# A change to a kernel

A Trainium2 kernel in raw Bass. Each change is traced through the code before it is run; then its result is given, and at the end why.

## The kernel

This version passes the check below. Parts that the changes do not touch are left out, as marked.

~~~python
from contextlib import ExitStack
import concourse.bass as bass
from concourse import mybir
F32 = mybir.dt.float32
I32 = mybir.dt.int32
I16 = mybir.dt.int16
U8 = mybir.dt.uint8
F8 = mybir.dt.float8e4
BF16 = mybir.dt.bfloat16
ALU = mybir.AluOpType
ACT = mybir.ActivationFunctionType
AX = mybir.AxisListType
def gnn_two_layers(nc, x, src, dst, ea3, ea64, wk_d, root_d, gamma0, beta0,
                   w1_d, b1_d, w2_d, b2_d, gamma1, beta1, out):
    P = 128
    N, C = x.shape
    E = src.shape[0]
    NK = wk_d.shape[0]
    HID = w1_d.shape[1]
    D = ea3.shape[1]
    SLOTS = 4
    CH = 8
    T = -(-E // (P * CH * SLOTS)) * CH * SLOTS
    NCH = T // CH
    AHEAD = SLOTS
    STEP = 2
    IDXS = STEP * CH
    GATHERED = CH // 2 * 16
    LEAD_TRIPS = 4
    WIN = 12
    KIN = NK + 1
    ZW = KIN * WIN
    RW = CH * WIN
    NR = -(-(N + WIN) // RW)
    NPAD = NR * RW
    PN = 125
    NT = N // PN
    TPB = 7
    NB = -(-NT // TPB)
    NQ = -(-NT // 4)
    FULL = E // P
    REST = E - FULL * P
    BLK = -(-T // P)
    LASTROWS = FULL - (BLK - 1) * P
    TB = T - (BLK - 1) * P
    GROUP = 2
    GWIN = 20
    PAIRS = NT * GWIN
    G = T // GROUP
    GPC = CH // GROUP
    NA = -(-(N + GWIN) // 4) * 4
    MB = 2
    KEPT = 2 * MB
    AB = 4 * PN
    NAB = -(-N // AB)
    SPLIT = 3
    OVER_AT = 2
    HIGH_BITS = -0x0F0F0F10
    COUNT_SCALE = 512.0
    NOWHERE = -8192.0
    MAGIC = 12582912.0
    EPS = 1e-5
# ... lines 63 to 65 left out
    with ctx:
        def sb(name, shape, dt=F32):
            return ctx.enter_context(nc.sbuf_tensor(name, shape, dt))
        def sem(name):
            return ctx.enter_context(nc.semaphore(name))
# ... lines 71 to 73 left out
        dst_col = sb("dst_col", [P, T])
        rel = sb("rel", [P, T + STEP * CH])
        comb = sb("comb", [P, T + STEP * CH])
        srcp = sb("srcp", [P, T + STEP * CH])
        missed_row = sb("missed_row", [P, 1])
        missed_any = sb("missed_any", [1, 2], I32)
        base_f = sb("base_f", [1, T + 1])
        base = sb("base", [1, T], I32)
        turn = sb("turn", [1, G], I32)
        basis = sb("basis", [P, T + STEP * CH, KIN])
        place = adj[:, :, :].rearrange("p t w -> p (t w)").bitcast(F32)
        sizes = [BLK * P * D, BLK * P, BLK * P, D * T * 2, T * 4, T, T, T, T, T, T,
                 BLK * P, BLK * P]
        ends = [sum(sizes[:n + 1]) for n in range(len(sizes))]
        lead = NT * NA // 4 - ends[-1]
        (ea3_rows, src_rows_f, dst_rows_f, w_lohi, w_pair, real, missed, missed2, srcf, srcj, steps_bad,
         src_rows, dst_rows) = (
            place[:, lead + e - n:lead + e] for n, e in zip(sizes, ends))
        ea3_rows = ea3_rows.rearrange("p (b e d) -> p b e d", b=BLK, e=P)
        src_rows_f = src_rows_f.rearrange("p (b e) -> p b e", b=BLK)
        dst_rows_f = dst_rows_f.rearrange("p (b e) -> p b e", b=BLK)
        src_rows = src_rows.bitcast(I32).rearrange("p (b e) -> p b e", b=BLK)
        dst_rows = dst_rows.bitcast(I32).rearrange("p (b e) -> p b e", b=BLK)
        w_lohi = w_lohi.rearrange("p (d t s) -> p d t s", d=D, s=2)
        w_pair = w_pair.rearrange("p (t s) -> p t s", s=4)
# ... lines 99 to 103 left out
        agg = sb("agg", [P, 2, NPAD])
        x_nm = sb("x_nm", [PN, NT + 2, C])
        u = sb("u", [P, N])
        hid = rows[:, :, :, :].rearrange("p s t c -> p (s t c)")[:, 0:N]
        xroot = u[0:PN, 0:(NT + 1) * C].rearrange("p (t c) -> p t c", c=C)
        xt = u[0:C, (NT + 1) * C:(NT + 1) * C + PN]
        x_now = sb("x_now", [PN, C])
        zero = sb("zero", [P, 1])
        ident = sb("ident", [P, P])
        ones = sb("ones", [P, P])
        iota_i = pair[:, 0, 0:2, :].rearrange("p t w -> p (t w)").bitcast(I32)
        iota_h = sb("iota_h", [P, PAIRS], I16)
        iota_f = sb("iota_f", [P, PN])
# ... lines 117 to 151 left out
        x1_dram = nc.dram_tensor("x1_scratch", (N, C), F32).ap()
        ps = ctx.enter_context(nc.psum_tensor("ps", [P, 8, 512], F32))
# ... lines 154 to 159 left out
        x_loaded, weights_loaded, vecs_loaded = sem("x_loaded"), sem("weights_loaded"), sem("vecs_loaded")
        pool_step = sem("pool_step")
        ident_ready, iota_ready, ones_ready = sem("ident_ready"), sem("iota_ready"), sem("ones_ready")
        src_f_ready, dst_f_ready = sem("src_f_ready"), sem("dst_f_ready")
        src_turned, dst_turned, ea3_turned = sem("src_turned"), sem("dst_turned"), sem("ea3_turned")
        src_col_ready, dst_col_ready, basis_in = sem("src_col_ready"), sem("dst_col_ready"), sem("basis_in")
        base_ready = sem("base_ready")
        base_spread, missed_ready, missed_summed, flag_ready = (
            sem("base_spread"), sem("missed_ready"), sem("missed_summed"), sem("flag_ready"))
        over_ready, over_summed, over_flag_ready = sem("over_ready"), sem("over_summed"), sem("over_flag_ready")
        xt_turned, xt_ready, xroot_done, xroot_ready = (
            sem("xt_turned"), sem("xt_ready"), sem("xroot_done"), sem("xroot_ready"))
        idx_ready, idx_loaded = sem("idx_ready"), sem("idx_loaded")
# ... lines 173 to 216 left out
        def upper_halves(a):
            lead = [slice(None)] * (len(a.shape) - 1)
            return a.bitcast(BF16)[(*lead, slice(1, None, 2))]
        def node_major(a):
            return a.rearrange("(t p) c -> p t c", p=PN)
        def bank_tiles(layer, b):
            if layer == 0:
                return range(max(0, NT - (NB - b) * TPB), NT - (NB - 1 - b) * TPB)
            return range(b * TPB, min((b + 1) * TPB, NT))
        def tiles_of(a, layer, b):
            ts = bank_tiles(layer, b)
            return a[:, ts[0]:ts[-1] + 1, :]
        def nodes_of(v, layer, b):
            ts = bank_tiles(layer, b)
            return v[:, ts[0]:ts[-1] + 1]
# ... lines 232 to 234 left out
        def _(sp):
            sp.wait_ge(pads_set, 3)
            def load_rows(tile, d, loaded, per):
                lead = (BLK - 1) * P * P
                view = d if per == 1 else d.rearrange("e d -> (e d)")
                sp.dma_start(tile[:, 0:BLK - 1], view[0:lead * per].rearrange(
                    "(b r k) -> r b k", b=BLK - 1, r=P)).then_inc(loaded, 16)
                sp.dma_start(tile[0:LASTROWS, BLK - 1], view[lead * per:FULL * P * per].rearrange(
                    "(r k) -> r k", r=LASTROWS)).then_inc(loaded, 16)
                sp.dma_start(tile[LASTROWS:LASTROWS + 1, BLK - 1, 0:REST * per],
                             view[FULL * P * per:E * per].rearrange("(r k) -> r k", r=1)).then_inc(loaded, 16)
# ... lines 246 to 258 left out
            def load_ea(c, s):
                sp.wait_ge(z_done, c * 2 + 2)
                sp.dma_start(rows[:, s, :, C:P], ea64_full[:, bass.ds(c * CH, CH), :]).then_inc(ea_loaded[s], 16)
# ... lines 262 to 287 left out
        def _(pool):
            nc.gpsimd.memset(ident[:, :], 0.0).then_inc(pool_step, 1)
            nc.gpsimd.iota(iota_i[:, :], pattern=[[1, PAIRS]], base=0, channel_multiplier=0).then_inc(iota_ready, 1)
            pool.wait_ge(pool_step, 1)
            nc.gpsimd.affine_select(out=ident[:, :], in_=ident[:, :], compare_op=ALU.not_equal, fill=1.0,
                                    base=0, pattern=[[-1, P]], channel_multiplier=1).then_inc(ident_ready, 1)
            def gather_chunk(i, s, in_step):
                c = i * SLOTS + s
# ... lines 296 to 300 left out
                for t in range(CH):
# ... lines 302 to 305 left out
                    pool.indirect_dma_start(
                        rows[:, s, t, 0:C], None, x,
                        bass.IndirectOffsetOnAxis(ap=idx[:, s * CH + t:s * CH + t + 1], axis=0)).then_inc(gathered[s][t // (CH // 2)], 16)
            for s in range(SLOTS):
                gather_chunk(0, s, in_step=False)
# ... lines 311 to 316 left out
            def gather_again(of, layer):
                with pool.Fori(0, T) as t:
                    pool.wait_ge(fb_idx_ready[layer], t + 1)
                    pool.wait_ge(fb_added[layer], t * NR + 1)
                    pool.sem_inc(begun, 1)
                    pool.indirect_dma_start(
                        rows[:, 0, 0, 0:C], None, of,
                        bass.IndirectOffsetOnAxis(ap=fb_idx[:, 0:1], axis=0)).then_inc(fb_fetched[layer], 16)
            pool.wait_ge(flag_ready, 1)
            flag = pool.value_load(missed_any[0:1, 0:1], min_val=0, max_val=1 << 30)
            with pool.If(flag > 0):
# ... lines 328 to 335 left out
        def _(pe):
            pe.wait_ge(ident_ready, 1)
            def turn_rows(dstp, rows_of, turned):
                for b in range(BLK):
                    n = P if b < BLK - 1 else TB
                    last = nc.tensor.transpose(dstp[:, b * P:b * P + n], rows_of(b)[0:n, :], ident[0:n, 0:n])
                last.then_inc(turned, 1)
# ... lines 343 to 347 left out
            pe.wait_ge(src_col_ready, 1)
            pe.wait_ge(base_ready, 1)
            nc.tensor.matmul(ps[:, 6, 0:T], ones[0:1, :], base_f[0:1, 0:T], start=True, stop=True)
            nc.tensor.matmul(ps[:, 4, 0:T], ones[0:1, :], base_f[0:1, 1:T + 1],
                             start=True, stop=True).then_inc(base_spread, 1)
            pe.wait_ge(ea3_loaded, 48)
            for d in range(D):
                turn_rows(ps[:, (0, 1, 7)[d], :], lambda b: ea3_rows[:, b, :, d], ea3_turned)
            pe.wait_ge(missed_ready, 1)
            nc.tensor.matmul(ps[0:1, 5, 0:1], missed_row[:, 0:1], ones[:, 0:1],
                             start=True, stop=True).then_inc(missed_summed, 1)
            pe.wait_ge(flag_ready, 1)
            def turn_x():
                nc.tensor.transpose(xt_ps, x_now[:, :], ident[0:PN, 0:PN]).then_inc(xt_turned, 1)
            def through_root(j):
                pe.wait_ge(xt_ready, j + 1)
                nc.tensor.matmul(xroot_ps, xt[:, :], root[:, :], start=True, stop=True).then_inc(xroot_done, 1)
            def count_pairs(c, g, n, par=0):
                t = g * GROUP + n
                if n == 0:
                    if t % (CH // 2) == 0:
                        pe.wait_ge(oh_ready, c * 2 + (t // (CH // 2) + 1))
                    pe.wait_ge(adj_kept, c * GPC + (g + 1 + KEPT - MB))
                return nc.tensor.matmul(m_ps[0:PN, g % MB, 0:PAIRS], ohp[:, par, t, :], pair[:, par, t, :],
                                        start=(n == 0), stop=(n == GROUP - 1), skip_group_check=True)
            def carry_over(c, g, par):
                t = g * GROUP + GROUP - 1
                at = pe.value_load(bass.AP(turn, offset=c * GPC + g, ap=[[G, 1], [1, 1]]))
                nc.tensor.matmul(
                    m_ps[0:PN, (g + 1) % MB, 0:PAIRS].rearrange("p (j w) -> p j w", w=GWIN)[:, :, 0],
                    ohp[:, par, t, :],
                    bass.AP(pair, offset=at + (par * CH + t) * PAIRS, ap=[[2 * CH * PAIRS, P], [GWIN, NT]]),
                    start=False, stop=True, skip_group_check=True).then_inc(m_ready, 1)
            def sum_ea(par, z_of):
                nc.tensor.matmul(t_ps[C:P, par, RW:2 * RW], ident[:, C:P], z_of[:, :, NK, :],
                                 start=True, stop=True)
            def through_kernels(par, z_of, ready):
                for k in range(NK):
                    low = C * (k % 2)
                    last = nc.tensor.matmul(t_ps[low:low + C, par, 0:RW], wk[:, k, :], z_of[0:C, :, k, :],
                                            start=(k < 2), stop=(k >= NK - 2))
                last.then_inc(ready, 1)
            def count_edges(par, hot_of):
                return nc.tensor.matmul(t_ps[0:C, par, RW:2 * RW], upper_halves(ones[:, 0:C]),
                                        upper_halves(hot_of)[:, :, NK * WIN:ZW], start=True, stop=True)
# ... lines 393 to 396 left out
            def chunk(i, s, first=False):
                c, par = i * SLOTS + s, s % 2
                prev, two = 1 - par, i * (SLOTS // STEP) + s // STEP
                for t in range(CH):
                    g, n = t // GROUP, t % GROUP
                    if g + 1 < GPC:
                        count_pairs(c, g + 1, n, par)
                    else:
                        count_pairs(i * SLOTS + (s + 1), 0, n, prev)
                    if n == GROUP - 1:
                        carry_over(c, g, par)
                    half = t // (CH // 2)
                    if t == 0:
                        pe.wait_ge(ea_loaded[s], i * 16 + 16)
                        pe.wait_ge(whot_ready, c + 1)
                    if t % (CH // 2) == 0:
                        pe.wait_ge(gathered[s][half], i * GATHERED + GATHERED)
                        pe.wait_ge(zsb_ready, c * 2 + (half + 1))
                    at = (t % (CH // 2)) * ZW
                    last = nc.tensor.matmul(z_ps[:, half, at:at + ZW], rows[:, s, t, :], whot[:, par, t, :],
                                            start=True, stop=True)
                    if t % (CH // 2) == CH // 2 - 1:
                        last.then_inc(z_done, 1)
                    if t == CH // 2 - 1 and not first:
                        pe.wait_ge(zsb_ready, c * 2 + 2)
                        if par == 0:
                            pe.wait_ge(xroot_ready, two + 1)
                        else:
                            pe.wait_ge(xt_ready, two + 1)
                        sum_ea(prev, z_sb[:, prev, :, :, :])
                        through_kernels(prev, z_sb[:, prev, :, :, :], t_ready)
                if par == 0:
                    pe.wait_ge(x_copied, two + 1)
                pe.wait_ge(added, c * CH + CH)
                count_edges(par, whot[:, par, :, :]).then_inc(whot_used, 1)
                if par == 0:
                    turn_x()
                else:
                    through_root(two)
            for s in range(SLOTS):
                chunk(0, s, first=(s == 0))
            with pe.Fori(1, NCH // SLOTS) as i:
                for s in range(SLOTS):
                    chunk(i, s)
            pe.wait_ge(zsb_ready, NCH * 2 + 2)
            pe.wait_ge(xroot_ready, NCH // STEP + 1)
            sum_ea(1, z_sb[:, 1, :, :, :])
            through_kernels(1, z_sb[:, 1, :, :, :], t_ready)
            flag = pe.value_load(missed_any[0:1, 0:1], min_val=0, max_val=1 << 30)
            with pe.If(flag > 0):
                pe.wait_ge(agg_done, 1)
                with pe.Fori(0, T) as t:
                    with pe.Fori(0, NR) as r:
                        n = t * NR + r
                        pe.wait_ge(fb_fetched[0], t * 16 + 16)
# ... lines 452 to 465 left out
            for b in range(NB):
# ... lines 467 to 471 left out
                if b == 1:
                    pe.wait_ge(counts_loaded, 16)
                    nc.tensor.transpose(ps[0:PN, 7, 0:NT], cnt_rows[:, :], ident[0:NT, 0:NT]).then_inc(counts_turned, 1)
            def batch_sums(layer):
                for n, (wait, ready) in enumerate(((h_summed, sums_ready), (sq_summed, vars_ready))):
                    for b in range(NB):
                        pe.wait_ge(wait[layer], b + 1)
                        last = nc.tensor.matmul(ps[0:PN, 6 + n, 0:C], ones[0:PN, 0:PN], bank_sums[:, n, b, :],
                                                start=(b == 0), stop=(b == NB - 1))
                    last.then_inc(ready[layer], 1)
            batch_sums(0)
            def adj_part(b, j):
                return adj8[0:PN, j, b * AB:min((b + 1) * AB, N)]
            def sum_part(b, low):
                return ps[low:low + C, b, 0:min(AB, N - b * AB)]
# ... lines 487 to 493 left out
            for b in range(NAB):
# ... lines 495 to 498 left out
                if b == OVER_AT:
                    pe.wait_ge(over_ready, 1)
                    nc.tensor.matmul(ps[0:1, 7, 0:1], missed_row[:, 0:1], ones[:, 0:1], start=True, stop=False)
                    nc.tensor.matmul(ps[0:1, 7, 0:1], over_row[:, 0:1], ones[0:PN, 0:1],
                                     start=False, stop=True).then_inc(over_summed, 1)
            pe.wait_ge(over_flag_ready, 1)
            flag1 = pe.value_load(missed_any[0:1, 1:2], min_val=0, max_val=1 << 30)
            with pe.If(flag1 > 0):
                with pe.Fori(0, T) as t:
                    with pe.Fori(0, NR) as r:
# ... lines 509 to 511 left out
                        nc.tensor.matmul(ps[C:P, 7, 0:RW], rows[:, 0, 0, 0:C], fb_hot[:, :],
                                         start=True, stop=True).then_inc(fb_t[1], 1)
            def hid_bank(b):
                return (7, 0)[b % 2]
            def through_w1(b):
                n = min(AB, N - b * AB)
                pe.wait_ge(u_act_ready, b + 1)
                pe.wait_ge(u_dve_ready, b + 1)
                if b >= 2:
                    pe.wait_ge(hid_ready, b - 1)
                nc.tensor.matmul(ps[:, hid_bank(b), 0:n], w1[:, :], u[:, b * AB:b * AB + n],
                                 start=True, stop=True).then_inc(hid_ps_ready, 1)
            def through_w2(j):
                b = j // TPB
                pe.wait_ge(hid_ready, j * PN // AB + 1)
                last = nc.tensor.matmul(ps[0:PN, 1 + b, (j % TPB) * C:(j % TPB + 1) * C],
                                        hid[:, j * PN:(j + 1) * PN], w2[:, :], start=True, stop=True)
                if j in (bank_tiles(1, b)[-1], NT - 1):
                    last.then_inc(h1_ps_ready, 1)
# ... lines 531 to 538 left out
        def _(act):
# ... lines 540 to 544 left out
            def lay_out(first, to, n=IDXS):
                nc.scalar.copy(bass.AP(idx, offset=to, ap=[[AHEAD * CH, P], [1, n]]),
                               src_col[:, bass.ds(first, n)]).then_inc(idx_ready, 1)
            act.wait_ge(src_col_ready, 1)
            lay_out(CH, CH, CH)
            for n in range(1, AHEAD // STEP):
                lay_out(n * IDXS, n * IDXS)
            act.wait_ge(flag_ready, 1)
            def copy_x(i):
                nc.scalar.copy(x_now[:, :], x_nm[:, bass.ds(i, 1), :].rearrange("p t c -> p (t c)")).then_inc(x_copied, 1)
            def keep_x(i):
                act.wait_ge(xt_turned, i + 1)
                nc.scalar.copy(xt[:, :], xt_ps).then_inc(xt_ready, 1)
                copy_x(i + 1)
# ... lines 559 to 561 left out
            def keep_xroot(i):
                act.wait_ge(xroot_done, i + 1)
                nc.scalar.copy(xroot[:, bass.ds(i, 1), :].rearrange("p t c -> p (t c)"), xroot_ps
                               ).then_inc(xroot_ready, 1)
            def keep_pairs(c, g):
                start = act.value_load(bass.AP(base, offset=c * CH + g * GROUP, ap=[[T, 1], [1, 1]]))
                act.wait_ge(m_ready, c * GPC + (g + 1))
                act.wait_ge(adj_kept, c * GPC + (g + KEPT))
                nc.scalar.copy(bass.AP(adj, offset=start, ap=[[NT * NA, PN], [NA, NT], [1, GWIN]]),
                               m_ps[0:PN, g % MB, 0:PAIRS].rearrange("p (j w) -> p j w", w=GWIN)
                               ).then_inc(adj_kept, 1)
            def keep_z(c, par, half):
                if half == 0:
                    act.wait_ge(t_ready, c + 1)
                act.wait_ge(z_done, c * 2 + (2 * SLOTS + half + 1))
                n = CH // 2
                nc.scalar.copy(z_sb[:, par, half * n:(half + 1) * n, :, :],
                               z_ps[:, half, 0:n * ZW].rearrange("p (w k n) -> p w k n", w=n, k=KIN)
                               ).then_inc(zsb_ready, 1)
            def two_chunks(i, first=False):
                for par in range(STEP):
                    c = i * STEP + par
                    for g in range(GPC):
                        keep_pairs(c, g)
                        if g == 0 and not (first and par == 0):
                            keep_z(i * STEP + (par - 1), 1 - par, 1)
                        elif g == GPC // 2:
                            keep_z(c, par, 0)
                    if par == 0:
                        keep_x(i)
                    else:
                        keep_xroot(i)
                lay_out((i * STEP + AHEAD) * CH, (i & 1) * IDXS)
# ... lines 595 to 606 left out
                            for half in range(2):
                                m = CH // 2
                                last = nc.scalar.copy(
                                    z_sb[:, 0, half * m:(half + 1) * m, :, :],
                                    z_ps[:, half, 0:m * ZW].rearrange("p (w k n) -> p w k n", w=m, k=KIN))
                            last.then_inc(fb_zsb, 1)
            flag = act.value_load(missed_any[0:1, 0:1], min_val=0, max_val=1 << 30)
            with act.If(flag > 0):
                act.wait_ge(agg_done, 1)
                copy_fb_idx(0)
            def batch_std(layer):
                for b in range(NB):
                    act.wait_ge(centred[layer], b + 1)
                    nc.scalar.activation(tiles_of(sq, layer, b), tiles_of(h, layer, b), ACT.Square).then_inc(squared[layer], 1)
                act.wait_ge(vars_ready[layer], 1)
                nc.scalar.activation(std[:, :], ps[0:PN, 7, 0:C], ACT.Sqrt, bias=eps[:, 0:1], scale=1.0 / N
                                     ).then_inc(std_ready[layer], 1)
            def square(layer, b):
                act.wait_ge(ln_centred[layer], b + 1)
                nc.scalar.activation(tiles_of(sq, layer, b), tiles_of(h, layer, b), ACT.Square).then_inc(ln_squared[layer], 1)
            def node_std(layer, b):
                act.wait_ge(ln_sq_summed[layer], b + 1)
                nc.scalar.activation(nodes_of(ln_std, layer, b), nodes_of(ln_sq_sum, layer, b), ACT.Sqrt,
                                     bias=eps[:, 0:1], scale=1.0 / C).then_inc(ln_std_ready[layer], 1)
# ... lines 631 to 669 left out
        def _(dve):
            steps = [0]
            def then_wait(instruction):
                steps[0] += 1
                instruction.then_inc(dve_step, 1)
                dve.wait_ge(dve_step, steps[0])
            nc.vector.memset(zero[:, :], 0.0).then_inc(zero_ready, 1)
            nc.vector.memset(src_rows[0:TB, BLK - 1, :], 0).then_inc(pads_set, 1)
            nc.vector.memset(dst_rows[0:TB, BLK - 1, :], int(NOWHERE)).then_inc(pads_set, 1)
            nc.vector.memset(ea3_rows[0:TB, BLK - 1, :, :], 0.0).then_inc(pads_set, 1)
            nc.vector.memset(ones[:, :], 1.0).then_inc(ones_ready, 1)
            nc.vector.memset(eps[:, :], EPS).then_inc(eps_ready, 1)
            nc.vector.memset(base_f[0:1, T:T + 1], float(N))
# ... lines 683 to 685 left out
            nc.vector.tensor_copy(src_rows_f[:, 0:BLK - 1, :], src_rows[:, 0:BLK - 1, :])
            nc.vector.tensor_copy(src_rows_f[0:TB, BLK - 1, :], src_rows[0:TB, BLK - 1, :]).then_inc(src_f_ready, 1)
            dve.wait_ge(dst_loaded, 48)
            nc.vector.tensor_copy(dst_rows_f[:, 0:BLK - 1, :], dst_rows[:, 0:BLK - 1, :])
            nc.vector.tensor_copy(dst_rows_f[0:TB, BLK - 1, :], dst_rows[0:TB, BLK - 1, :]).then_inc(dst_f_ready, 1)
            dve.wait_ge(src_turned, 1)
            nc.vector.tensor_copy(src_col[:, T:T + AHEAD * CH], ps[:, 4, 0:AHEAD * CH])
            nc.vector.tensor_copy(srcf[:, :], ps[:, 4, 0:T])
            nc.vector.tensor_copy(src_col[:, 0:T], ps[:, 4, 0:T]).then_inc(src_col_ready, 1)
            dve.wait_ge(dst_turned, 1)
            nc.vector.tensor_copy(base_f[0:1, 0:T], ps[0:1, 5, 0:T]).then_inc(base_ready, 1)
            nc.vector.tensor_copy(base[0:1, 0:T], ps[0:1, 5, 0:T])
            nc.vector.tensor_copy(dst_col[:, :], ps[:, 5, 0:T]).then_inc(dst_col_ready, 1)
            nc.vector.memset(basis[:, :, NK], 1.0)
            nc.vector.memset(basis[:, T:T + STEP * CH, 0:NK], 0.0)
            nc.vector.memset(comb[:, T:T + STEP * CH], -1.0)
            nc.vector.memset(srcp[:, T:T + STEP * CH], 0.0)
            nc.vector.memset(rel[:, T:T + STEP * CH], -1.0)
            dve.wait_ge(src_col_ready, 1)
            then_wait(nc.vector.tensor_scalar(srcj[:, :], srcf[:, :], 1.0 / PN, -0.496, ALU.mult, ALU.add))
            then_wait(nc.vector.tensor_scalar(srcj[:, :], srcj[:, :], MAGIC, -MAGIC, ALU.add, ALU.add))
            nc.vector.scalar_tensor_tensor(out=srcp[:, 0:T], in0=srcj[:, :], scalar=-float(PN), in1=srcf[:, :],
                                           op0=ALU.mult, op1=ALU.add)
            dve.wait_ge(base_ready, 1)
            dve.wait_ge(dst_col_ready, 1)
            dve.wait_ge(base_spread, 1)
            then_wait(nc.vector.tensor_tensor(rel[:, 0:T], dst_col[:, :], ps[:, 6, 0:T], ALU.subtract))
            group_rel = missed2.rearrange("p (g n) -> p g n", n=GROUP)
            then_wait(nc.vector.tensor_tensor(
                group_rel, dst_col[:, :].rearrange("p (g n) -> p g n", n=GROUP),
                ps[:, 6, 0:T].rearrange("p (g n) -> p g n", n=GROUP)[:, :, 0:1].to_broadcast([P, G, GROUP]),
                ALU.subtract))
            then_wait(nc.vector.scalar_tensor_tensor(out=comb[:, 0:T], in0=srcj[:, :], scalar=float(GWIN),
                                                     in1=missed2[:, :], op0=ALU.mult, op1=ALU.add))
            then_wait(nc.vector.tensor_scalar(real[:, :], dst_col[:, :], 0.0, None, ALU.is_ge))
            nc.vector.scalar_tensor_tensor(out=missed[:, :], in0=rel[:, 0:T], scalar=0.0, in1=real[:, :],
                                           op0=ALU.is_lt, op1=ALU.mult)
            nc.vector.tensor_tensor(missed2[:, :], dst_col[:, :], ps[:, 4, 0:T], ALU.is_gt)
            group_step = steps_bad[0:1, 0:G]
            then_wait(nc.vector.tensor_tensor(group_step, base_f[0:1, GROUP:T + 1:GROUP], base_f[0:1, 0:T:GROUP],
                                              ALU.subtract))
            then_wait(nc.vector.tensor_scalar(turn[0:1, :], group_step, 0.0, float(GWIN - 1), ALU.max, ALU.min))
            then_wait(nc.vector.tensor_scalar(group_step, group_step, float(GWIN - 1), None, ALU.is_gt))
            then_wait(nc.vector.tensor_tensor(missed[0:1, 0:G], missed[0:1, 0:G], group_step, ALU.add))
            then_wait(nc.vector.tensor_tensor(srcf[0:1, :], base_f[0:1, 1:T + 1], base_f[0:1, 0:T], ALU.subtract))
            then_wait(nc.vector.tensor_tensor(missed[:, :], missed[:, :], missed2[:, :], ALU.add))
            nc.vector.tensor_scalar(steps_bad[0:1, :], srcf[0:1, :], 1.0, None, ALU.is_lt)
            then_wait(nc.vector.tensor_scalar(srcf[0:1, :], srcf[0:1, :], float(WIN - 1), None, ALU.is_gt))
            then_wait(nc.vector.tensor_tensor(missed[0:1, :], missed[0:1, :], steps_bad[0:1, :], ALU.add))
            then_wait(nc.vector.tensor_tensor(missed[0:1, :], missed[0:1, :], srcf[0:1, :], ALU.add))
            then_wait(nc.vector.tensor_tensor(missed[0:1, 0:1], missed[0:1, 0:1], base_f[0:1, 0:1], ALU.add))
            nc.vector.reduce_sum(missed_row[:, :], missed[:, :], axis=AX.X).then_inc(missed_ready, 1)
            dve.wait_ge(missed_summed, 1)
            nc.vector.tensor_copy(missed_any[0:1, 0:1], ps[0:1, 5, 0:1]).then_inc(flag_ready, 1)
            for d in range(D):
                dve.wait_ge(ea3_turned, d + 1)
                last = nc.vector.tensor_scalar(w_lohi[:, d, :, 1], ps[:, (0, 1, 7)[d], 0:T], 0.0, 1.0,
                                               ALU.max, ALU.min)
            last.then_inc(basis_in, 1)
            dve.wait_ge(basis_in, 1)
            then_wait(nc.vector.tensor_scalar(w_lohi[:, :, :, 0], w_lohi[:, :, :, 1], -1.0, 1.0, ALU.mult, ALU.add))
            for hi in range(2):
                last = nc.vector.tensor_tensor(w_pair[:, :, 2 * hi:2 * hi + 2], w_lohi[:, 0, :, :],
                                               w_lohi[:, 1, :, hi:hi + 1].to_broadcast([P, T, 2]), ALU.mult)
            then_wait(last)
            for hi in range(2):
                last = nc.vector.tensor_tensor(basis[:, 0:T, 4 * hi:4 * hi + 4], w_pair[:, :, :],
                                               w_lohi[:, 2, :, hi:hi + 1].to_broadcast([P, T, 4]), ALU.mult)
            then_wait(last)
            dve.wait_ge(iota_ready, 1)
            nc.vector.tensor_copy(iota_f[:, :], iota_i[:, 0:PN])
            then_wait(nc.vector.tensor_copy(iota_h[:, :], iota_i[:, 0:PAIRS]))
            def each(v, n):
                return v.rearrange("p (t a) -> p t a", a=1).to_broadcast([P, v.shape[-1], n])
            def build_weights(c, par):
                dve.wait_ge(whot_ready, c)
                nc.vector.tensor_tensor(hot[:, :, :], iota_p.rearrange("p (a w) -> p a w", a=1).to_broadcast([P, CH, WIN]), each(rel[:, bass.ds(c * CH, CH)], WIN), ALU.is_equal
                                        ).then_inc(hot_ready, 1)
                dve.wait_ge(whot_used, c)
                dve.wait_ge(hot_ready, c + 1)
                nc.vector.tensor_tensor(
                    whot[:, par, :, :].rearrange("p t (k w) -> p t k w", k=KIN),
                    hot[:, :, :].rearrange("p t (a w) -> p t a w", a=1).to_broadcast([P, CH, KIN, WIN]),
                    basis[:, bass.ds(c * CH, CH), :].rearrange("p t (k a) -> p t k a", a=1
                                                               ).to_broadcast([P, CH, KIN, WIN]),
                    ALU.mult).then_inc(whot_ready, 1)
            def build_pairs(c, par, half):
                n = CH // 2
                for t in range(half * n, (half + 1) * n):
                    nc.vector.tensor_scalar(pair[:, par, t, :], iota_h[:, :], comb[:, bass.ds(c * CH + t, 1)], None,
                                            ALU.is_equal)
                for t in range(half * n, (half + 1) * n):
                    last = nc.vector.tensor_scalar(ohp[:, par, t, :], iota_h[:, 0:PN], srcp[:, bass.ds(c * CH + t, 1)],
                                                   None, ALU.is_equal)
                last.then_inc(oh_ready, 1)
            def starts_of(c, ts):
                return [dve.value_load(bass.AP(base, offset=c * CH + t, ap=[[T, 1], [1, 1]])) for t in ts]
            def add_windows(c, par, at):
                dve.wait_ge(t_ready, c + 3)
                for t in range(CH):
                    view = bass.AP(agg, offset=at[t], ap=[[2 * NPAD, P], [NPAD, 2], [1, WIN]])
                    dve.wait_ge(added, c * CH + (t + 2 * CH))
                    nc.vector.tensor_tensor(
                        view, view, t_ps[:, par, 0:2 * RW].rearrange("p (a w) -> p a w", a=2)[:, :, t * WIN:(t + 1) * WIN],
                        ALU.add).then_inc(added, 1)
            nc.vector.memset(fb_hot[:, :], 0.0).then_inc(added, 2 * CH)
            dve.wait_ge(agg_cleared, 1)
            nc.vector.memset(adj[0:PN, :, N:NA], 0).then_inc(adj_kept, KEPT)
            nc.vector.memset(fb_rel[:, :], 0.0).then_inc(zsb_ready, 2)
            nc.vector.memset(over_row[:, :], 0.0).then_inc(whot_used, 1)
            nc.vector.memset(ln_sum[:, :], 0.0).then_inc(xroot_ready, 1)
            nc.vector.memset(t_ps, 0.0).then_inc(t_ready, 2)
            then_wait(nc.vector.tensor_copy(iota_p, iota_f[:, 0:WIN]))
            for c in range(STEP):
                for half in range(2):
                    build_pairs(c, c, half)
                build_weights(c, c)
            def two_chunks(i, first=False):
                for par in range(STEP):
                    c, after, before = i * STEP + par, i * STEP + (par + STEP), i * STEP + (par - 1)
                    adds = not (first and par == 0)
                    dve.wait_ge(m_ready, c * GPC + (GPC // 2 + 1))
                    if adds:
                        at = starts_of(before, range(CH // 2))
                    build_pairs(after, par, 0)
                    if adds:
                        at += starts_of(before, range(CH // 2, CH))
                        add_windows(before, 1 - par, at)
                    dve.wait_ge(m_ready, c * GPC + (GPC + 1))
                    build_pairs(after, par, 1)
                    build_weights(after, par)
            two_chunks(0, first=True)
            with nc.Fori(1, NCH // STEP, engines=[dve.engine], head_slot={dve.engine: 0}) as i:
                two_chunks(i)
            add_windows(NCH - 1, 1, starts_of(NCH - 1, range(CH)))
            nc.vector.tensor_tensor(fold[:, :], ident[:, 0:C], ident[:, C:P], ALU.add).then_inc(fold_ready, 1)
            dve.wait_ge(added, T + 2 * CH)
            dve.sem_inc(agg_done, 1)
            def all_ranges(t, layer, into, of):
                nc.vector.tensor_copy(fb_rel[:, 0:1], dst_col[:, bass.ds(t, 1)]).then_inc(fb_step[layer], 1)
                with dve.Fori(0, NR) as r:
                    n = t * NR + r
# ... lines 828 to 844 left out
                    view = into(r)
                    nc.vector.tensor_tensor(view, view, of, ALU.add).then_inc(fb_added[layer], 1)
                    dve.wait_ge(fb_added[layer], n + 2)
            flag = dve.value_load(missed_any[0:1, 0:1], min_val=0, max_val=1 << 30)
# ... lines 849 to 856 left out
            def spread(v, layer, b):
                return v.rearrange("p (a c) -> p a c", a=1).to_broadcast([PN, len(bank_tiles(layer, b)), C])
            def per_node(v, layer, b):
                return nodes_of(v, layer, b).rearrange("p (t a) -> p t a", a=1).to_broadcast(
                    [PN, len(bank_tiles(layer, b)), C])
            def from_bank(bank, layer, b):
                return ps[0:PN, bank, 0:len(bank_tiles(layer, b)) * C].rearrange("p (t c) -> p t c", c=C)
            def sum_tiles(of, n, layer, b, done):
                nc.vector.tensor_reduce(bank_sums[:, n, b, :], tiles_of(of, layer, b).rearrange("p t c -> p c t"),
                                        AX.X, ALU.add).then_inc(done, 1)
            def batch_scale(layer, gamma):
                dve.wait_ge(sums_ready[layer], 1)
                for b in range(NB):
                    nc.vector.scalar_tensor_tensor(out=tiles_of(h, layer, b), in0=spread(ps[0:PN, 6, 0:C], layer, b),
                                                   scalar=-1.0 / N, in1=tiles_of(h, layer, b), op0=ALU.mult, op1=ALU.add
                                                   ).then_inc(centred[layer], 1)
                for b in range(NB):
                    dve.wait_ge(squared[layer], b + 1)
                    sum_tiles(sq, 1, layer, b, sq_summed[layer])
                dve.wait_ge(std_ready[layer], 1)
                then_wait(nc.vector.reciprocal(std[:, :], std[:, :]))
                then_wait(nc.vector.tensor_tensor(scale[:, :], std[:, :], gamma, ALU.mult))
            def scale_and_add(layer, b, added_to_it):
                nc.vector.tensor_tensor(tiles_of(h, layer, b), tiles_of(h, layer, b), spread(scale[:, :], layer, b),
                                        ALU.mult).then_inc(scaled[layer], 1)
                dve.wait_ge(scaled[layer], b + 1)
                nc.vector.tensor_tensor(tiles_of(h, layer, b), tiles_of(h, layer, b), added_to_it,
                                        ALU.add).then_inc(y_ready[layer], 1)
            def centre_nodes(layer, b):
                nc.vector.tensor_reduce(nodes_of(ln_sum, layer, b), tiles_of(h, layer, b), AX.X, ALU.add
                                        ).then_inc(ln_summed[layer], 1)
                dve.wait_ge(ln_summed[layer], b + 1)
                nc.vector.scalar_tensor_tensor(out=tiles_of(h, layer, b), in0=per_node(ln_sum, layer, b),
                                               scalar=-1.0 / C, in1=tiles_of(h, layer, b), op0=ALU.mult, op1=ALU.add
                                               ).then_inc(ln_centred[layer], 1)
            def sum_node_squares(layer, b):
                dve.wait_ge(ln_squared[layer], b + 1)
                nc.vector.tensor_reduce(nodes_of(ln_sq_sum, layer, b), tiles_of(sq, layer, b), AX.X, ALU.add
                                        ).then_inc(ln_sq_summed[layer], 1)
            def scale_nodes(layer, b, to, ready):
                dve.wait_ge(ln_std_ready[layer], b + 1)
                nc.vector.reciprocal(nodes_of(ln_rstd, layer, b), nodes_of(ln_std, layer, b)).then_inc(ln_rstd_ready[layer], 1)
                dve.wait_ge(ln_rstd_ready[layer], b + 1)
                nc.vector.tensor_tensor(tiles_of(to, layer, b), tiles_of(h, layer, b), per_node(ln_rstd, layer, b),
                                        ALU.mult).then_inc(ready, 1)
# ... lines 902 to 994 left out
_INS = ["x", "src", "dst", "edge_attr_3", "edge_attr_64", "L0_gnn_W", "L0_gnn_root", "L0_gnn_gamma",
        "L0_gnn_beta", "L1_gnn_W1", "L1_gnn_b1", "L1_gnn_W2", "L1_gnn_b2", "L1_gnn_bn_gamma", "L1_gnn_bn_beta"]
def kernel(**inputs):
# ... lines 998 to 1002 left out
    for name in _INS:
        a = np.ascontiguousarray(inputs[name])
        arrays[f"in_{name}"] = a
        args.append(nc.dram_tensor(f"in_{name}", a.shape, mybir.dt.from_np(a.dtype), kind="ExternalInput").ap())
    out = nc.dram_tensor("out", inputs["x"].shape, F32, kind="ExternalOutput").ap()
# ... lines 1008 to 1011 left out
~~~

## The check

Each version is built for the chip and then run in the instruction-level simulator with its race detector on. The run must end, and the outputs must be finite and agree with the reference within bounds. A version can fail by a data race, a semaphore race, a deadlock, NaN or inf, wrong values, a read of memory that it has not written, or a refusal by the build. The simulator fills memory that was never written with NaN and refuses most reads of bytes that still belong to an earlier tile.

## Change 1, to the kernel above

~~~diff
--- before.py
+++ after.py
@@ -82,11 +82,11 @@
         turn = sb("turn", [1, G], I32)
         basis = sb("basis", [P, T + STEP * CH, KIN])
         place = adj[:, :, :].rearrange("p t w -> p (t w)").bitcast(F32)
-        sizes = [BLK * P * D, BLK * P, BLK * P, D * T * 2, T * 4, T, T, T, T, T, T,
+        sizes = [BLK * P * D, BLK * P, BLK * P, D * T * 2, T * 4, T, T, T, T,
                  BLK * P, BLK * P]
         ends = [sum(sizes[:n + 1]) for n in range(len(sizes))]
         lead = NT * NA // 4 - ends[-1]
-        (ea3_rows, src_rows_f, dst_rows_f, w_lohi, w_pair, real, missed, missed2, srcf, srcj, steps_bad,
+        (ea3_rows, src_rows_f, dst_rows_f, w_lohi, w_pair, in_group, srcf, srcj, group_steps,
          src_rows, dst_rows) = (
             place[:, lead + e - n:lead + e] for n, e in zip(sizes, ends))
         ea3_rows = ea3_rows.rearrange("p (b e d) -> p b e d", b=BLK, e=P)
@@ -107,6 +107,8 @@
         hid = rows[:, :, :, :].rearrange("p s t c -> p (s t c)")[:, 0:N]
         xroot = u[0:PN, 0:(NT + 1) * C].rearrange("p (t c) -> p t c", c=C)
         xt = u[0:C, (NT + 1) * C:(NT + 1) * C + PN]
+        check = u[:, (NT + 1) * C + PN:(NT + 1) * C + PN + 3 * T].rearrange("p (n t) -> p n t", n=3)
+        missed, beyond, real = check[:, 0, :], check[:, 1, :], check[:, 2, :]
         x_now = sb("x_now", [PN, C])
         zero = sb("zero", [P, 1])
         ident = sb("ident", [P, P])
@@ -163,7 +165,7 @@
         src_f_ready, dst_f_ready = sem("src_f_ready"), sem("dst_f_ready")
         src_turned, dst_turned, ea3_turned = sem("src_turned"), sem("dst_turned"), sem("ea3_turned")
         src_col_ready, dst_col_ready, basis_in = sem("src_col_ready"), sem("dst_col_ready"), sem("basis_in")
-        base_ready = sem("base_ready")
+        base_ready, base_kept, rel_ready, beyond_ready = sem("base_ready"), sem("base_kept"), sem("rel_ready"), sem("beyond_ready")
         base_spread, missed_ready, missed_summed, flag_ready = (
             sem("base_spread"), sem("missed_ready"), sem("missed_summed"), sem("flag_ready"))
         over_ready, over_summed, over_flag_ready = sem("over_ready"), sem("over_summed"), sem("over_flag_ready")
@@ -353,10 +355,6 @@
             pe.wait_ge(ea3_loaded, 48)
             for d in range(D):
                 turn_rows(ps[:, (0, 1, 7)[d], :], lambda b: ea3_rows[:, b, :, d], ea3_turned)
-            pe.wait_ge(missed_ready, 1)
-            nc.tensor.matmul(ps[0:1, 5, 0:1], missed_row[:, 0:1], ones[:, 0:1],
-                             start=True, stop=True).then_inc(missed_summed, 1)
-            pe.wait_ge(flag_ready, 1)
             def turn_x():
                 nc.tensor.transpose(xt_ps, x_now[:, :], ident[0:PN, 0:PN]).then_inc(xt_turned, 1)
             def through_root(j):
@@ -435,6 +433,10 @@
                     through_root(two)
             for s in range(SLOTS):
                 chunk(0, s, first=(s == 0))
+                if s == 1:
+                    pe.wait_ge(missed_ready, 1)
+                    nc.tensor.matmul(ps[0:1, 7, 0:1], missed_row[:, 0:1], ones[:, 0:1],
+                                     start=True, stop=True).then_inc(missed_summed, 1)
             with pe.Fori(1, NCH // SLOTS) as i:
                 for s in range(SLOTS):
                     chunk(i, s)
@@ -442,6 +444,7 @@
             pe.wait_ge(xroot_ready, NCH // STEP + 1)
             sum_ea(1, z_sb[:, 1, :, :, :])
             through_kernels(1, z_sb[:, 1, :, :, :], t_ready)
+            pe.wait_ge(flag_ready, 1)
             flag = pe.value_load(missed_any[0:1, 0:1], min_val=0, max_val=1 << 30)
             with pe.If(flag > 0):
                 pe.wait_ge(agg_done, 1)
@@ -549,7 +552,7 @@
             lay_out(CH, CH, CH)
             for n in range(1, AHEAD // STEP):
                 lay_out(n * IDXS, n * IDXS)
-            act.wait_ge(flag_ready, 1)
+            act.wait_ge(base_kept, 1)
             def copy_x(i):
                 nc.scalar.copy(x_now[:, :], x_nm[:, bass.ds(i, 1), :].rearrange("p t c -> p (t c)")).then_inc(x_copied, 1)
             def keep_x(i):
@@ -610,6 +613,7 @@
                                     z_sb[:, 0, half * m:(half + 1) * m, :, :],
                                     z_ps[:, half, 0:m * ZW].rearrange("p (w k n) -> p w k n", w=m, k=KIN))
                             last.then_inc(fb_zsb, 1)
+            act.wait_ge(flag_ready, 1)
             flag = act.value_load(missed_any[0:1, 0:1], min_val=0, max_val=1 << 30)
             with act.If(flag > 0):
                 act.wait_ge(agg_done, 1)
@@ -694,7 +698,7 @@
             nc.vector.tensor_copy(src_col[:, 0:T], ps[:, 4, 0:T]).then_inc(src_col_ready, 1)
             dve.wait_ge(dst_turned, 1)
             nc.vector.tensor_copy(base_f[0:1, 0:T], ps[0:1, 5, 0:T]).then_inc(base_ready, 1)
-            nc.vector.tensor_copy(base[0:1, 0:T], ps[0:1, 5, 0:T])
+            nc.vector.tensor_copy(base[0:1, 0:T], ps[0:1, 5, 0:T]).then_inc(base_kept, 1)
             nc.vector.tensor_copy(dst_col[:, :], ps[:, 5, 0:T]).then_inc(dst_col_ready, 1)
             nc.vector.memset(basis[:, :, NK], 1.0)
             nc.vector.memset(basis[:, T:T + STEP * CH, 0:NK], 0.0)
@@ -709,34 +713,17 @@
             dve.wait_ge(base_ready, 1)
             dve.wait_ge(dst_col_ready, 1)
             dve.wait_ge(base_spread, 1)
-            then_wait(nc.vector.tensor_tensor(rel[:, 0:T], dst_col[:, :], ps[:, 6, 0:T], ALU.subtract))
-            group_rel = missed2.rearrange("p (g n) -> p g n", n=GROUP)
+            nc.vector.tensor_tensor(rel[:, 0:T], dst_col[:, :], ps[:, 6, 0:T], ALU.subtract).then_inc(rel_ready, 1)
             then_wait(nc.vector.tensor_tensor(
-                group_rel, dst_col[:, :].rearrange("p (g n) -> p g n", n=GROUP),
+                in_group.rearrange("p (g n) -> p g n", n=GROUP), dst_col[:, :].rearrange("p (g n) -> p g n", n=GROUP),
                 ps[:, 6, 0:T].rearrange("p (g n) -> p g n", n=GROUP)[:, :, 0:1].to_broadcast([P, G, GROUP]),
                 ALU.subtract))
-            then_wait(nc.vector.scalar_tensor_tensor(out=comb[:, 0:T], in0=srcj[:, :], scalar=float(GWIN),
-                                                     in1=missed2[:, :], op0=ALU.mult, op1=ALU.add))
-            then_wait(nc.vector.tensor_scalar(real[:, :], dst_col[:, :], 0.0, None, ALU.is_ge))
-            nc.vector.scalar_tensor_tensor(out=missed[:, :], in0=rel[:, 0:T], scalar=0.0, in1=real[:, :],
-                                           op0=ALU.is_lt, op1=ALU.mult)
-            nc.vector.tensor_tensor(missed2[:, :], dst_col[:, :], ps[:, 4, 0:T], ALU.is_gt)
-            group_step = steps_bad[0:1, 0:G]
-            then_wait(nc.vector.tensor_tensor(group_step, base_f[0:1, GROUP:T + 1:GROUP], base_f[0:1, 0:T:GROUP],
+            nc.vector.scalar_tensor_tensor(out=comb[:, 0:T], in0=srcj[:, :], scalar=float(GWIN),
+                                           in1=in_group[:, :], op0=ALU.mult, op1=ALU.add)
+            nc.vector.tensor_tensor(beyond[:, :], dst_col[:, :], ps[:, 4, 0:T], ALU.is_gt).then_inc(beyond_ready, 1)
+            then_wait(nc.vector.tensor_tensor(group_steps[0:1, 0:G], base_f[0:1, GROUP:T + 1:GROUP], base_f[0:1, 0:T:GROUP],
                                               ALU.subtract))
-            then_wait(nc.vector.tensor_scalar(turn[0:1, :], group_step, 0.0, float(GWIN - 1), ALU.max, ALU.min))
-            then_wait(nc.vector.tensor_scalar(group_step, group_step, float(GWIN - 1), None, ALU.is_gt))
-            then_wait(nc.vector.tensor_tensor(missed[0:1, 0:G], missed[0:1, 0:G], group_step, ALU.add))
-            then_wait(nc.vector.tensor_tensor(srcf[0:1, :], base_f[0:1, 1:T + 1], base_f[0:1, 0:T], ALU.subtract))
-            then_wait(nc.vector.tensor_tensor(missed[:, :], missed[:, :], missed2[:, :], ALU.add))
-            nc.vector.tensor_scalar(steps_bad[0:1, :], srcf[0:1, :], 1.0, None, ALU.is_lt)
-            then_wait(nc.vector.tensor_scalar(srcf[0:1, :], srcf[0:1, :], float(WIN - 1), None, ALU.is_gt))
-            then_wait(nc.vector.tensor_tensor(missed[0:1, :], missed[0:1, :], steps_bad[0:1, :], ALU.add))
-            then_wait(nc.vector.tensor_tensor(missed[0:1, :], missed[0:1, :], srcf[0:1, :], ALU.add))
-            then_wait(nc.vector.tensor_tensor(missed[0:1, 0:1], missed[0:1, 0:1], base_f[0:1, 0:1], ALU.add))
-            nc.vector.reduce_sum(missed_row[:, :], missed[:, :], axis=AX.X).then_inc(missed_ready, 1)
-            dve.wait_ge(missed_summed, 1)
-            nc.vector.tensor_copy(missed_any[0:1, 0:1], ps[0:1, 5, 0:1]).then_inc(flag_ready, 1)
+            then_wait(nc.vector.tensor_scalar(turn[0:1, :], group_steps[0:1, 0:G], 0.0, float(GWIN - 1), ALU.max, ALU.min))
             for d in range(D):
                 dve.wait_ge(ea3_turned, d + 1)
                 last = nc.vector.tensor_scalar(w_lohi[:, d, :, 1], ps[:, (0, 1, 7)[d], 0:T], 0.0, 1.0,
@@ -796,10 +783,27 @@
             nc.vector.memset(ln_sum[:, :], 0.0).then_inc(xroot_ready, 1)
             nc.vector.memset(t_ps, 0.0).then_inc(t_ready, 2)
             then_wait(nc.vector.tensor_copy(iota_p, iota_f[:, 0:WIN]))
+            dve.wait_ge(base_kept, 1)
             for c in range(STEP):
                 for half in range(2):
                     build_pairs(c, c, half)
                 build_weights(c, c)
+            dve.wait_ge(rel_ready, 1)
+            dve.wait_ge(beyond_ready, 1)
+            then_wait(nc.vector.tensor_scalar(real[:, :], dst_col[:, :], 0.0, None, ALU.is_ge))
+            then_wait(nc.vector.scalar_tensor_tensor(out=missed[:, :], in0=rel[:, 0:T], scalar=0.0, in1=real[:, :],
+                                                     op0=ALU.is_lt, op1=ALU.mult))
+            then_wait(nc.vector.tensor_tensor(missed[:, :], missed[:, :], beyond[:, :], ALU.add))
+            steps_of_tiles, steps_of_groups = beyond[0:1, :], real[0:1, 0:G]
+            nc.vector.tensor_tensor(steps_of_tiles, base_f[0:1, 1:T + 1], base_f[0:1, 0:T], ALU.subtract)
+            then_wait(nc.vector.tensor_tensor(steps_of_groups, base_f[0:1, GROUP:T + 1:GROUP], base_f[0:1, 0:T:GROUP],
+                                              ALU.subtract))
+            for steps_in, n, bound, op in ((steps_of_tiles, T, 1, ALU.is_lt), (steps_of_tiles, T, WIN - 1, ALU.is_gt),
+                                           (steps_of_groups, G, GWIN - 1, ALU.is_gt)):
+                then_wait(nc.vector.scalar_tensor_tensor(out=missed[0:1, 0:n], in0=steps_in, scalar=float(bound),
+                                                         in1=missed[0:1, 0:n], op0=op, op1=ALU.add))
+            then_wait(nc.vector.tensor_tensor(missed[0:1, 0:1], missed[0:1, 0:1], base_f[0:1, 0:1], ALU.add))
+            nc.vector.reduce_sum(missed_row[:, :], missed[:, :], axis=AX.X).then_inc(missed_ready, 1)
             def two_chunks(i, first=False):
                 for par in range(STEP):
                     c, after, before = i * STEP + par, i * STEP + (par + STEP), i * STEP + (par - 1)
@@ -815,6 +819,8 @@
                     build_pairs(after, par, 1)
                     build_weights(after, par)
             two_chunks(0, first=True)
+            dve.wait_ge(missed_summed, 1)
+            nc.vector.tensor_copy(missed_any[0:1, 0:1], ps[0:1, 7, 0:1]).then_inc(flag_ready, 1)
             with nc.Fori(1, NCH // STEP, engines=[dve.engine], head_slot={dve.engine: 0}) as i:
                 two_chunks(i)
             add_windows(NCH - 1, 1, starts_of(NCH - 1, range(CH)))
~~~

### Trace

1. The hunks, in order.
   - `sizes` loses two T entries. `real`, `missed`, `missed2`, `steps_bad` leave `place`; `in_group`, `group_steps` join `srcf`, `srcj` there.
   - `check` is a new view of `u`, three rows of T: `missed`, `beyond`, `real`.
   - New semaphores: `base_kept`, `rel_ready`, `beyond_ready`.
   - PE: the missed matmul into bank 5 and its two waits go from the prologue; a matmul into bank 7 appears after `chunk(0, 1)`. `flag_ready` is waited on before PE's `value_load`.
   - ACT: the wait before the loop becomes `base_kept`; `flag_ready` is waited on before its `value_load`.
   - DVE: `base` copy increments `base_kept`; the prologue check chain is cut; a new chain follows the four first builds; the flag copy follows `two_chunks(0)`.

2. `place` views. `sizes` has 4 scratch T entries plus `w_pair` at T * 4: entries are three row blocks, `w_lohi`, `w_pair`, T, T, T, T, two row blocks, 11 in all. Names: `ea3_rows, src_rows_f, dst_rows_f, w_lohi, w_pair, in_group, srcf, srcj, group_steps, src_rows, dst_rows`, 11. The slices match. `lead` grows by 2T, so the total still ends at the same byte.

3. Does `check` fit in `u`? The shapes are not printed, but the loop ties NT to the trips: ACT copies `x_nm` tile i+1 up to NCH / STEP, and `x_nm` has NT + 2. With NT = 16, C = 64, T = 256: NCH = 32, trips 16, tile 16 is within 18. Then N = 2000, and the view spans 17*64 + 125 = 1213 to 1213 + 768 = 1981, below 2000. `xroot` ends at 1088 and `xt` at 1213, so neither overlaps. With these inferred shapes it fits. The MLP's use of `u` comes long after the DVE check chain: the DVE's own writes in its later program, PE's reads behind `u_act_ready` and `u_dve_ready`. Further aliases in lines 117 to 151 are not visible.

4. Why could the scratch not stay in `adj`? ACT's `keep_pairs` writes `adj` once `m_ready` rises, which is possible after the first `oh_ready`. The new late chain reads `dst_col`, `rel`, `base_f`, `real`, `beyond`, `missed`: none lies in `place`. The prologue readers of `in_group`, `srcj`, `group_steps` all precede `build_pairs(0, 0, 0)` with waits behind them. No late read of `adj` bytes is left.

5. DVE prologue waits. `rel` lost its `then_wait` but is followed by waited instructions on the in-order DVE. The Trainium skill warns that a same-engine read-after-write needs a semaphore; the next `then_wait` (on `in_group`) gives one from a later DVE completion. `comb` reads `srcj` and `in_group`, both waited. `comb` itself and `beyond` are covered by the `group_steps` wait. `turn` reads `group_steps` after its wait. `srcj` reads and `rel` before `build_weights` stand.

6. Late chain by hand. `real` is written and waited. `missed = (rel < 0) * real`, waited. `missed += beyond`, waited; only then does `steps_of_tiles` overwrite row 0 of `beyond`, and `steps_of_groups` row 0 of `real`, whose last reader has completed. The first subtraction has no wait of its own, but the second, issued later on the same FIFO engine, does. The loop computes `(steps < 1) + missed`, `(steps > 11) + missed` over T, `(steps > 19) + missed` over G, each waited. Then `base_f[0]` is added and `reduce_sum` follows. The terms equal those removed. Each instruction has two SBUF inputs, all starting at partition 0, so quadrants agree.

7. Which waits went with removed `flag_ready`? For PE: it covered `turn` and drained PSUM reads of banks 4, 5, 6. `count_pairs` waits `oh_ready`, incremented after the whole DVE prologue, including reads of banks 0, 1, 7 and the `t_ps` memset (program order before). `carry_over` loads `turn` after that too. Lines 393 to 396 are left out. For ACT: `base_kept` covers `base`; `xt`, `adj`, `z_sb` writes wait `xt_turned`, `m_ready`, `z_done`; `copy_x` touches `x_now`. Both are sufficient.

8. Could it hang? PE, after chunk 1, needs `missed_ready`; DVE issues it before `two_chunks(0)` and needs nothing from PE beyond the prologue. DVE then waits `missed_summed` after `two_chunks(0)`, which needs `m_ready` up to 1*4 + 5 = 9. `m_ready` comes from `carry_over`, with c = 0, 1 giving 8 increments, plus any initial one in unseen lines. If the ninth came only from chunk 2, PE gets there after its missed matmul, which needs only `missed_ready`. DVE's `t_ready >= 3` for chunk 0 comes from PE chunk 1. PE chunk 1 needs `oh_ready` 5 for `count_pairs(2, 0)`, set by `build_pairs(2, 0, 0)` after `m_ready` 3; and `added >= 16`, met initially. Chunks 2 and 3 use builds 2 and 3 from `two_chunks(0)`. When DVE stops at `missed_summed`, PE is already past or about to pass that matmul. No cycle.

9. Is bank 7 idle at that point? The aliases `z_ps`, `m_ps`, `t_ps`, `xt_ps`, `xroot_ps` are in lines 154 to 159, unseen. Printed shapes: z has two halves of 4*108 = 432 columns, two banks; m has two of 320, two banks. PE waits `xroot_ready` before writing `t_ps[1]`, and `xt_ready` before `t_ps[0]`; these waits fit xt and xroot sharing the t banks. At most two t banks then give six for z, m and t, and two others. The numbering of the two others cannot be read. If `xroot_ps` lay in bank 7, ACT's `keep_xroot(0)` could collide with the new matmul; nothing printed places it there.

10. The bank's other users: the ea3 transpose in bank 7 was read before `basis_in`, before `missed_ready`. The flag copy waits `missed_summed`. Later PE uses of bank 7 (`counts_turned`) come after PE's wait on `flag_ready`, which signals that copy's completion.

11. Readers of `missed_any`. Pool waits `flag_ready` already, PE and ACT gained it. DVE's own load follows `dve.wait_ge(added, T + 2 * CH)`, fed by DVE additions issued after the copy, so the copy is complete. All semaphores count one increment for threshold one.

12. Weighing: no printed line yields a fault. The riskiest new access is the bank 7 matmul amid the pipeline; its ordering is closed by `missed_ready`, `missed_summed` and `flag_ready`, while its bank being spare rests on the inferred six-bank layout. The second risk is `check` within `u`, closed by 1981 < 2000 for the inferred sizes. The forecast is that the version passes.

Verdict before the run: it passes the check (chance of passing: 84 in 100).

### Result

The version passed the check. It also gave the right result on a Trainium2 chip.

## Why change 1 passed

A near version failed with a data race:

~~~text
RaceCondition: Single-core race (core 0)
READ(base) without proper synchronization with prior op WRITE(base) which is DVE instruction #18, but this READ is only synchronized with DVE instructions through #16.
Prior Instruction I-2648 : DVE TensorCopy out=[dt.int32@base_set:[[416, 1], [1, 416]]] in=[dt.float32@ps_set+2560:[[4096, 1], [1, 416]]]  update:S[base_kept]++1
Current Instruction I-2157 : ACT TensorLoad out=[R[Activation_tmp_load_base_2156]] in=[dt.int32@base_set:[[416, 1], [1, 1]]] 
~~~

From that version to this one:

~~~diff
--- before.py
+++ after.py
@@ -553,4 +553,5 @@
             for n in range(1, AHEAD // STEP):
                 lay_out(n * IDXS, n * IDXS)
+            act.wait_ge(base_kept, 1)
             def copy_x(i):
                 nc.scalar.copy(x_now[:, :], x_nm[:, bass.ds(i, 1), :].rearrange("p t c -> p (t c)")).then_inc(x_copied, 1)
~~~

The easiest place to break is ACT's first read of `base`. `keep_pairs` calls `act.value_load(bass.AP(base, ...))` before its `act.wait_ge(m_ready, ...)`, so the `m_ready` wait cannot protect that load. Before the change, `act.wait_ge(flag_ready, 1)` stood ahead of the loop. The flag copy came after `tensor_copy(base...)` and many waited DVE instructions, so it covered `base` as well. The change moves the flag out of the prologue, and the cover goes with it.

Two lines replace it: `.then_inc(base_kept, 1)` on the DVE copy into `base`, and `act.wait_ge(base_kept, 1)` before ACT's loop.

The near version keeps the increment and lacks only ACT's wait. Its message names the pair: the DVE TensorCopy I-2648, instruction #18, which updates `base_kept`, and the ACT TensorLoad I-2157, synchronized only through #16. In the printed order the copies into `base_f` and `base` directly follow the one into `src_col`, so #16 is likely that copy, which ACT waits for through `src_col_ready`.

The deciding rule is in the message: a read needs synchronization with the prior write on another engine. The Trainium skill's architecture overview agrees that engines run in parallel and synchronize only through semaphores. The near version on a chip: not run. The passing version was also right on a chip.

The trace in hindsight. The forecast was right. Step 7 decided it: "`base_kept` covers `base`", though it did not note that the load precedes the `m_ready` wait.

Step 3 is false in "NT = 16", "T = 256", "NCH = 32, trips 16" and "1981, below 2000", repeated in step 12. The message prints T = 416, so NCH = 52 and there are 26 trips. `keep_xroot(25)` needs NT of at least 25, and 512 columns per matmul limit `PAIRS` to NT = 25. The `fold` operands give C = 64. The view ends at 1664 + 125 + 1248 = 3037, below N of at least 3125.

Step 6's "Each instruction has two SBUF inputs" is false: the `tensor_scalar` into `real` and the `reduce_sum` have one each. The others have two, all from partition 0, so its conclusion about quadrants stands.

Step 9's "two of 320" should be 500.

Step 9 left bank 7 open because the PSUM aliases are left out. The result settles it for this check, as it does the fit of `check`.

To carry over. When a late flag's wait is moved out of a prologue, list every buffer it covered by program order, and give each reader on another engine that no other wait ahead of it covers its own wait before its first read, including a register load that stands ahead of the loop's other waits.
